# A change to a kernel

A Trainium2 kernel in Tile for eight cores. Each change is traced through the code before it is run; then its result is given, and at the end why.

## The inputs

From the reference program:

~~~python
kernel_name = 'mk_flamingo_gated_d1_seqx_r8_ebb956'
~~~

The reference program's inputs, by name, type and shape, before any split over the cores:

~~~text
x: bfloat16 [32, 100, 128]
ctx_1024: bfloat16 [32, 1444, 128]
g_xattn: bfloat16 [1]
g_ffn: bfloat16 [1]
L0_xattn_Wq: bfloat16 [128, 128]
L0_xattn_Wk: bfloat16 [128, 128]
L0_xattn_Wv: bfloat16 [128, 128]
L0_xattn_Wo: bfloat16 [128, 128]
L0_xattn_bo: bfloat16 [128]
L0_ffn_router_w: bfloat16 [8, 128]
L0_ffn_w1: bfloat16 [8, 128, 256]
L0_ffn_w2: bfloat16 [8, 256, 128]
~~~

## The kernel

This version passes the check below.

~~~python
import numpy as np
from concourse import bass, mybir
F32 = mybir.dt.float32
BF = mybir.dt.bfloat16
ALU = mybir.AluOpType
ACT = mybir.ActivationFunctionType
ENG = mybir.EngineType
CORES = ("core_a", "core_b", "hbm")
NB, T, D, E = 4, 100, 128, 8
NK = 448
def input_shard_spec():
    return {"x": (CORES, None, None), "ctx_1024": (CORES, None, None)}
def kernel(tc, ins, outs):
    nc = tc.nc
    x, ctx, out = ins["x"], ins["ctx_1024"], outs[0]
    SCALE = float(1.0 / np.sqrt(np.float32(8)))
    uid = [0]
    with (
        tc.sbuf_pool(name="sb", bufs=1) as sb,
        tc.psum_pool(name="ps", bufs=1) as ps,
        tc.manual_schedule(engines={ENG.PE, ENG.Activation, ENG.DVE, ENG.Pool, ENG.SP}),
    ):
        def bank(k, shape, dt=F32, nb=1):
            uid[0] += 1
            n = int(np.prod(shape[1:]))
            t = ps.tile(
                [128, nb * (512 if dt == F32 else 1024)], dt, offset=2048 * k, name=f"b{k}_{uid[0]}"
            )
            v = t[0 : shape[0], 0:n]
            if len(shape) == 3:
                v = v.rearrange("p (a b) -> p a b", a=shape[1])
            elif len(shape) == 4:
                v = v.rearrange("p (a b c) -> p a b c", a=shape[1], b=shape[2])
            return v
        def S(shape, dt, nm):
            return sb.tile(shape, dt, name=nm)
        xt = S([T, 2, 2, D], BF, "xt")
        nc.sync.dma_start(
            out=xt[:].rearrange("p h j d -> p h (j d)"),
            in_=x.rearrange("b t d -> (b t d)").rearrange("(h p f) -> p h f", h=2, p=T),
        )
        ct = S([T, 4, D], BF, "ct")
        nc.scalar.dma_start(
            out=ct[:].rearrange("q r d -> q (r d)"),
            in_=ctx[:, 0:T, :].rearrange("b (p r) d -> b p (r d)", r=4),
        )
        wa = {n: S([D, D], BF, "wa" + n) for n in ["Wk", "Wq", "Wv", "Wo"]}
        nc.sync.dma_start(out=wa["Wk"][:], in_=ins["L0_xattn_Wk"][:, :])
        nc.sync.dma_start(out=wa["Wq"][:], in_=ins["L0_xattn_Wq"][:, :])
        nc.scalar.dma_start(out=wa["Wv"][:], in_=ins["L0_xattn_Wv"][:, :])
        gs = S([T, 2], BF, "gs")
        nc.sync.dma_start(out=gs[:, 0:1], in_=ins["g_xattn"][:].partition_broadcast(T))
        nc.sync.dma_start(out=gs[:, 1:2], in_=ins["g_ffn"][:].partition_broadcast(T))
        bo = S([T, D], BF, "bo")
        nc.sync.dma_start(out=bo[:], in_=ins["L0_xattn_bo"][:].partition_broadcast(T))
        rw = S([E, D], BF, "rw")
        nc.sync.dma_start(out=rw[:], in_=ins["L0_ffn_router_w"][:, :])
        nc.sync.dma_start(out=wa["Wo"][:], in_=ins["L0_xattn_Wo"][:, :])
        w1s = S([D, E, 256], BF, "w1s")
        nc.sync.dma_start(out=w1s[:], in_=ins["L0_ffn_w1"].rearrange("e d f -> d e f"))
        w2s = S([128, E, 2, D], BF, "w2s")
        nc.sync.dma_start(
            out=w2s[:].rearrange("p e c d -> p e (c d)"),
            in_=ins["L0_ffn_w2"].rearrange("e (p c) d -> p e (c d)", c=2),
        )
        scr = S([1, 2], F32, "scr")
        nc.vector.memset(scr[:], 0.0)
        nc.scalar.activation(scr[:, 1:2], scr[:, 0:1], ACT.Exp)
        identb = S([128, 128], BF, "identb")
        nc.gpsimd.memset(identb[:], 1.0)
        nc.gpsimd.affine_select(
            identb[:], identb[:], pattern=[[-1, 128]], compare_op=ALU.is_equal, fill=0.0, base=0, channel_multiplier=1
        )
        tri = S([128, 64], BF, "tri")
        nc.vector.memset(tri[:], 1.0)
        for hh in range(2):
            tv = tri[64 * hh : 64 * hh + 64, :]
            nc.gpsimd.affine_select(
                tv, tv, pattern=[[1, 64]], compare_op=ALU.is_ge, fill=0.0, base=0, channel_multiplier=-1
            )
        ntri = S([128, 36], BF, "ntri")
        nc.vector.memset(ntri[:], 0.0)
        for hh in range(2):
            tv = ntri[64 * hh : 64 * hh + 64, :]
            nc.gpsimd.affine_select(
                tv, tv, pattern=[[1, 36]], compare_op=ALU.is_ge, fill=-1e30, base=0, channel_multiplier=-1
            )
        hm3 = S([128, 4, 4], F32, "hm3")
        nc.vector.memset(hm3[:], 1.0)
        nc.gpsimd.affine_select(
            hm3[:], hm3[:], pattern=[[-32, 4], [-8, 4]], compare_op=ALU.is_ge, fill=0.0, base=0, channel_multiplier=1
        )
        nc.gpsimd.affine_select(
            hm3[:], hm3[:], pattern=[[32, 4], [8, 4]], compare_op=ALU.is_ge, fill=0.0, base=7, channel_multiplier=-1
        )
        mhalf = S([T, 1], F32, "mhalf")
        nc.vector.memset(mhalf[:], -0.5)
        identf = S([128, 128], F32, "identf")
        nc.vector.tensor_copy(identf[:], identb[:])
        hm = S([128, 4], F32, "hm")
        nc.vector.tensor_reduce(
            hm[:], hm3[:].rearrange("p g j -> p j g"), axis=mybir.AxisListType.X, op=ALU.max
        )
        ctT = S([D, NK], BF, "ctT")
        nc.vector.memset(ctT[:, 400:NK], 0.0)
        vx = S([128, 4, 16, 9], BF, "vx")
        nc.vector.memset(vx[:, :, :, 8:9], 1.0)
        pA = [[S([128, 828], BF, f"pA{h}{g}") for g in range(2)] for h in range(2)]
        pB = [[S([128, 288], BF, f"pB{h}{g}") for g in range(2)] for h in range(2)]
        for h in range(2):
            for g in range(2):
                nc.vector.memset(pA[h][g][:, 800:828], 0.0)
        hTs = [S([128, 2, 428], BF, f"hT{i}") for i in range(3)]
        for i in range(3):
            nc.vector.memset(hTs[i][:, :, 400:428], 0.0)
        def ln_stats(src, nm):
            st = S([T, 2, 6], F32, nm + "st")
            mv = S([T, 2, 2], F32, nm + "mv")
            ve = S([T, 2], F32, nm + "ve")
            rs = S([T, 2], F32, nm + "rs")
            for j in range(2):
                nc.vector.bn_stats(st[:, j, :], src[:, j, :])
            for j in range(2):
                nc.vector.bn_aggr(mv[:, j, :], st[:, j, :])
            nc.vector.tensor_scalar(ve[:], mv[:, :, 1], 1e-5, None, ALU.add)
            nc.gpsimd.tensor_tensor(rs[:], ve[:], mhalf[:].to_broadcast([T, 2]), ALU.pow)
            return mv, rs
        def ln_apply(dst, src, mv, rs):
            for j in range(2):
                nc.vector.tensor_scalar(
                    dst[:, j, :], src[:, j, :], mv[:, j, 0:1], rs[:, j : j + 1], ALU.subtract, ALU.mult
                )
        ln1 = [ln_stats(xt[:, h, :, :], f"l1{h}") for h in range(2)]
        pst = bank(0, [128, 4, T], BF)
        for r in range(4):
            nc.tensor.transpose(pst[:, r, :], ct[:, r, :], identb[0:T, 0:T])
        nc.scalar.copy(
            ctT[:, 0:400].rearrange("p (b q r) -> p r b q", b=4, r=4), pst.rearrange("p r (b q) -> p r b q", b=4)
        )
        def wtrans(n, k, eng):
            p = bank(k, [128, D], BF)
            nc.tensor.transpose(p, wa[n][:], identb[:])
            w = S([128, D], BF, n + "T")
            eng(w[:], p)
            return w[:]
        WkT = wtrans("Wk", 1, nc.scalar.copy)
        WqT = wtrans("Wq", 2, nc.scalar.copy)
        psk = bank(4, [128, NK])
        nc.tensor.matmul(psk, WkT, ctT[:], start=True, stop=True)
        kT = S([128, NK], BF, "kT")
        nc.scalar.copy(kT[:], psk)
        WvT = wtrans("Wv", 3, nc.scalar.copy)
        qx = [S([128, 2, 4, T], BF, f"qx{h}") for h in range(2)]
        xn = [S([T, 2, D], BF, f"xn{h}") for h in range(2)]
        def query_T(h, copy):
            px = bank(6, [128, 2, T], BF)
            for j in range(2):
                nc.tensor.transpose(px[:, j, :], xn[h][:, j, :], identb[0:T, 0:T])
            xnT = S([128, 2 * T], BF, f"xnT{h}")
            copy(xnT[:].rearrange("p (t j) -> p j t", j=2), px)
            return xnT
        def q_mm(xnT, k):
            psq = bank(k, [128, 2, T])
            nc.tensor.matmul(psq.rearrange("p b t -> p (b t)"), WqT, xnT[:], start=True, stop=True)
            return psq
        ln_apply(xn[0], xt[:, 0, :, :], *ln1[0])
        xnT0 = query_T(0, nc.vector.tensor_copy)
        q0a = q_mm(xnT0, 7)
        q0b = q_mm(xnT0, 2)
        psv = bank(5, [128, 2, 2, D])
        for hf in range(2):
            for ab in range(2):
                for bi in range(2):
                    k0 = (2 * hf + bi) * T + 64 * ab
                    nc.tensor.matmul(
                        psv[64 * bi : 64 * bi + 64, hf, ab, :], ctT[:, k0 : k0 + 64], WvT, start=True, stop=True
                    )
        for i in range(2):
            nc.vector.tensor_scalar(qx[0][:, :, i, :], q0a, hm[:, i : i + 1], None, ALU.mult)
        for i in range(2, 4):
            nc.scalar.mul(qx[0][:, :, i, :], q0b, hm[:, i : i + 1])
        tg = S([T, 2], F32, "tg")
        nc.scalar.activation(tg[:], gs[:], ACT.Tanh)
        nc.scalar.copy(vx[:, :, :, 0:8], psv.rearrange("p h a (n d) -> p (h a) n d", d=8))
        def stile(k):
            uid[0] += 1
            return ps.tile([128, 2, 512], F32, offset=2048 * k, name=f"s{uid[0]}")
        def scores(h, gp, which, k):
            s = stile(k)
            for gi in range(2):
                g = 2 * gp + gi
                r = slice(32 * g, 32 * g + 32)
                if which == 1:
                    nc.tensor.matmul(
                        s[:, gi, 0:144].rearrange("p (j t) -> p j t", j=4), identb[:],
                        ntri[:].unsqueeze(1).to_broadcast([128, 4, 36]), start=True, stop=False,
                    )
            for gi in range(2):
                g = 2 * gp + gi
                r = slice(32 * g, 32 * g + 32)
                for bi in range(2):
                    k0 = (2 * h + bi) * T
                    o = slice(64 * bi, 64 * bi + 64)
                    if which == 0:
                        nc.tensor.matmul(
                            s[o, gi, 0:400], kT[r, k0 : k0 + 64],
                            qx[h][r, bi, :, :].rearrange("p j t -> p (j t)"), start=True, stop=True,
                        )
                    else:
                        nc.tensor.matmul(
                            s[o, gi, 0:144], kT[r, k0 + 64 : k0 + 128], qx[h][r, bi, :, 64:T],
                            start=False, stop=True,
                        )
            return s
        def expo(h, gp, which, s):
            n = 400 if which == 0 else 144
            p = (pA if which == 0 else pB)[h][gp]
            nc.scalar.activation(
                p[:, 0 : 2 * n].rearrange("p (g f) -> p g f", g=2), s[:, :, 0:n], ACT.Exp, scale=SCALE
            )
        def mask(h, gp):
            v = pA[h][gp][:, 0:800].rearrange("p (g t) -> p g t", g=8)[:, :, 0:64]
            nc.vector.tensor_tensor(v, v, tri[:].unsqueeze(1).to_broadcast([128, 8, 64]), ALU.mult)
        def pv(h, gp, ab, y):
            for hh in range(8):
                hd = gp * 8 + hh
                for bi in range(2):
                    if ab == 0:
                        rr = slice(64 * bi, 64 * bi + 64)
                        nc.tensor.matmul(
                            y[:, bi, 9 * hd : 9 * hd + 9], pA[h][gp][rr, hh * T : hh * T + 128],
                            vx[rr, 2 * h, hd, :], start=(hd == 0), stop=False,
                        )
                    else:
                        rr = slice(64 * bi, 64 * bi + 36)
                        nc.tensor.matmul(
                            y[64:T, bi, 9 * hd : 9 * hd + 9], pB[h][gp][rr, hh * 36 : hh * 36 + 36],
                            vx[rr, 2 * h + 1, hd, :], start=False, stop=False,
                        )
        def pv_close(h, y):
            for bi in range(2):
                rr = slice(64 * bi, 64 * bi + 64)
                nc.tensor.matmul(
                    y[:, bi, 144:153], pA[h][0][rr, 0:128], vx[rr, 2 * h, 0, :], start=False, stop=True
                )
        rD = S([T, 2, 2, 16], F32, "rD")
        yn = [S([T, 2, D], BF, f"yn{h}") for h in range(2)]
        yT = [S([128, T, 2], BF, f"yT{h}") for h in range(2)]
        x1 = [S([T, 2, D], F32, f"x1{h}") for h in range(2)]
        x2 = [S([T, 2, D], BF, f"x2{h}") for h in range(2)]
        x2T = [S([128, 2, T], BF, f"x2T{h}") for h in range(2)]
        x1F = [S([128, 2, T], F32, f"x1F{h}") for h in range(2)]
        def norm_y(h, pyf):
            v = pyf[0:T, :, 0:144].rearrange("p b (h n) -> p b h n", n=9)
            nc.vector.reciprocal(rD[:, h, :, :], v[:, :, :, 8])
            nc.vector.tensor_tensor(
                yn[h][:].rearrange("p b (n d) -> p b n d", d=8), v[:, :, :, 0:8],
                rD[:, h, :, :].unsqueeze(3).to_broadcast([T, 2, 16, 8]), ALU.mult,
            )
        def y_T(h, k, copy):
            p = bank(k, [128, 2, T], BF)
            for bi in range(2):
                nc.tensor.transpose(p[:, bi, :], yn[h][:, bi, :], identb[0:T, 0:T])
            copy(yT[h][:].rearrange("p t j -> p (t j)"), p.rearrange("p b t -> p (b t)"))
        def wo(h, k):
            p = bank(k, [T, 2, D])
            for j in range(2):
                nc.tensor.matmul(p[:, j, :], yT[h][:, :, j], WoT, start=True, stop=True)
            return p
        def resid(h, p):
            nc.vector.scalar_tensor_tensor(x1[h][:], p, tg[:, 0:1], xb[:, h, :, :], ALU.mult, ALU.add)
        def x1_T(h, k, copy):
            p = bank(k, [128, 2, T])
            for j in range(2):
                nc.tensor.transpose(p[:, j, :], x1[h][:, j, :], identf[0:T, 0:T])
            copy(x1F[h][:], p)
        def x2_T(h, k, copy):
            p = bank(k, [128, 2, T], BF)
            for j in range(2):
                nc.tensor.transpose(p[:, j, :], x2[h][:, j, :], identb[0:T, 0:T])
            copy(x2T[h][:], p)
        wg = [S([T, 2, E], F32, f"wg{h}") for h in range(2)]
        rt = [dict(
            ls=S([T, 2, E], F32, f"ls{h}"), m8=S([T, 2, 8], F32, f"m8{h}"), dl=S([T, 2], F32, f"dl{h}"),
            th=S([T, 2], F32, f"th{h}"), s=S([T, 2, E], F32, f"s{h}"), q=S([T, 2, E], F32, f"q{h}"),
        ) for h in range(2)]
        bc = lambda ap: ap.to_broadcast([T, 2, E])
        def logits(h, k):
            lg = bank(k, [T, 2, E])
            for j in range(2):
                nc.tensor.matmul(lg[:, j, :], x1F[h][:, j, :], rwT[:], start=True, stop=True)
            return lg
        def router_a(h, lg, rs):
            r = rt[h]
            nc.vector.tensor_tensor(r["ls"][:], lg, bc(rs[:].unsqueeze(2)), ALU.mult)
            for j in range(2):
                nc.vector.max(r["m8"][:, j, :], r["ls"][:, j, :])
            nc.vector.tensor_tensor(r["dl"][:], r["m8"][:, :, 0], r["m8"][:, :, 1], ALU.subtract)
            nc.vector.tensor_tensor(r["q"][:], r["ls"][:], bc(r["m8"][:, :, 0:1]), ALU.is_equal)
            nc.vector.tensor_tensor(r["s"][:], r["ls"][:], bc(r["m8"][:, :, 1:2]), ALU.is_ge)
        def router_b(h):
            r = rt[h]
            nc.scalar.activation(r["th"][:], r["dl"][:], ACT.Tanh, scale=0.5)
            nc.vector.tensor_scalar(r["s"][:], r["s"][:], phg[:], None, ALU.mult)
            nc.vector.scalar_tensor_tensor(r["q"][:], r["q"][:], tg[:, 1:2], r["s"][:], ALU.mult, ALU.subtract)
        def router_c(h):
            r = rt[h]
            for j in range(2):
                nc.vector.scalar_tensor_tensor(
                    wg[h][:, j, :], r["q"][:, j, :], r["th"][:, j : j + 1], r["s"][:, j, :], ALU.mult, ALU.add
                )
        def mm1(h, ep):
            p = stile(2 * (ep % 2))
            for ei in range(2):
                for c in range(2):
                    nc.tensor.matmul(
                        p[:, ei, c * 200 : c * 200 + 200],
                        w1s[:, 2 * ep + ei, :].rearrange("p (f c) -> p c f", c=2)[:, c, :],
                        x2T[h][:].rearrange("p j t -> p (j t)"),
                        start=True, stop=True,
                    )
            return p
        def gelu(u, p):
            nc.scalar.activation(hTs[u % 3][:, :, 0:400], p[:, :, 0:400], ACT.Gelu)
        def mm2(u, ep):
            p = bank(4 + u % 2, [128, 2, 2, D])
            for ei in range(2):
                for j in range(2):
                    for c in range(2):
                        o = c * 200 + j * T
                        nc.tensor.matmul(
                            p[:, ei, j, :], hTs[u % 3][:, ei, o : o + 128], w2s[:, 2 * ep + ei, c, :],
                            start=(c == 0), stop=(c == 1),
                        )
            return p
        prod = [S([T, 2, 2, D], BF, f"prod{i}") for i in range(3)]
        accx = [S([T, 2, D], F32, f"accx{h}") for h in range(2)]
        ob = [S([T, 256], BF, f"ob{h}") for h in range(2)]
        def comb(u, h, ep, p):
            w = wg[h][:, :, 2 * ep : 2 * ep + 2].rearrange("p j e -> p e j").unsqueeze(3)
            nc.vector.tensor_tensor(prod[u % 3][:], p[0:T], w.to_broadcast([T, 2, 2, D]), ALU.mult)
        def acc(u, ep, pa):
            for ei in range(2):
                nc.tensor.matmul(
                    pa[:], identb[0:T, :], prod[u % 3][:, ei, :, :].rearrange("p j d -> p (j d)"),
                    start=(ep == 0 and ei == 0), stop=(ep == 2 and ei == 1),
                )
        def comb_last(h, p, pa):
            nc.vector.tensor_tensor(
                accx[h][:], x1[h][:], pa[0:T].rearrange("p (j d) -> p j d", j=2), ALU.add
            )
            for ei in range(2):
                e = 6 + ei
                for j in range(2):
                    dst = ob[h][:, j * D : j * D + D] if e == E - 1 else accx[h][:, j, :]
                    nc.vector.scalar_tensor_tensor(
                        dst, p[0:T, ei, j, :], wg[h][:, j, e : e + 1], accx[h][:, j, :], ALU.mult, ALU.add
                    )
        every = S([T, 2, 8, 256], BF, "every")
        def send(h):
            ev = every[:, h, :, :]
            with tc.collective(replica_groups=[list(range(8))], shared_outs=[ev], sems=1) as cc:
                (recv,) = cc.sems
                inc = cc.remote_dma_broadcast_einops(ev, ob[h][:], remote_sem=recv, repeat="R p f -> S p R f")
                cc.wait_inc(recv, inc, acquire=[ev])
            dst = out.rearrange("b t d -> (b t d)").rearrange("(r h p f) -> h p r f", r=8, h=2, p=T)
            nc.sync.dma_start(out=dst[h], in_=ev)
        a00 = scores(0, 0, 0, 0)
        nc.gpsimd.tensor_scalar(xn[1][:, 0, :], xt[:, 1, 0, :], ln1[1][0][:, 0, 0:1], ln1[1][1][:, 0:1], ALU.subtract, ALU.mult)
        nc.gpsimd.tensor_scalar(xn[1][:, 1, :], xt[:, 1, 1, :], ln1[1][0][:, 1, 0:1], ln1[1][1][:, 1:2], ALU.subtract, ALU.mult)
        expo(0, 0, 0, a00)
        xnT1 = query_T(1, nc.vector.tensor_copy)
        a01 = scores(0, 1, 0, 2)
        expo(0, 1, 0, a01)
        q1 = q_mm(xnT1, 7)
        qs1 = S([128, 2, T], BF, "qs1")
        nc.vector.tensor_copy(qs1[:], q1)
        b00 = scores(0, 0, 1, 4)
        expo(0, 0, 1, b00)
        for i in range(4):
            nc.vector.tensor_scalar(qx[1][:, :, i, :], qs1[:], hm[:, i : i + 1], None, ALU.mult)
        bt = S([T, D], F32, "bt")
        xb = S([T, 2, 2, D], F32, "xb")
        nc.gpsimd.tensor_scalar(bt[:], bo[:], tg[:, 0:1], None, ALU.mult)
        nc.gpsimd.tensor_tensor(
            xb[:].rearrange("p h j d -> p (h j) d"), bt[:].unsqueeze(1).to_broadcast([T, 4, D]),
            xt[:].rearrange("p h j d -> p (h j) d"), ALU.add,
        )
        b01 = scores(0, 1, 1, 0)
        expo(0, 1, 1, b01)
        mask(0, 0)
        y0 = stile(6)
        pv(0, 0, 0, y0)
        mask(0, 1)
        a10 = scores(1, 0, 0, 2)
        expo(1, 0, 0, a10)
        pv(0, 1, 0, y0)
        pv(0, 0, 1, y0)
        a11 = scores(1, 1, 0, 4)
        expo(1, 1, 0, a11)
        pv(0, 1, 1, y0)
        pv_close(0, y0)
        rst = S([E, 6], F32, "rst")
        rmv = S([E, 2], F32, "rmv")
        rwc = S([E, D], F32, "rwc")
        nc.vector.bn_stats(rst[:], rw[:])
        nc.vector.bn_aggr(rmv[:], rst[:])
        nc.vector.tensor_scalar(rwc[:], rw[:], rmv[:, 0:1], None, ALU.subtract)
        phg = S([T, 1], F32, "phg")
        nc.vector.tensor_scalar(phg[:], tg[:, 1:2], 0.5, None, ALU.mult)
        norm_y(0, y0)
        b10 = scores(1, 0, 1, 0)
        expo(1, 0, 1, b10)
        b11 = scores(1, 1, 1, 2)
        expo(1, 1, 1, b11)
        mask(1, 0)
        WoT = wtrans("Wo", 0, nc.vector.tensor_copy)
        y_T(0, 6, nc.vector.tensor_copy)
        mask(1, 1)
        o0 = wo(0, 7)
        resid(0, o0)
        y1 = stile(4)
        pv(1, 0, 0, y1)
        pv(1, 1, 0, y1)
        psr = bank(1, [128, E])
        nc.tensor.transpose(psr, rwc[:], identf[0:E, 0:E])
        rwT = S([D, E], F32, "rwT")
        nc.scalar.copy(rwT[:], psr)
        nc.scalar.activation(scr[:, 1:2], scr[:, 0:1], ACT.Gelu)
        x1_T(0, 6, nc.scalar.copy)
        l20 = ln_stats(x1[0], "l20")
        pv(1, 0, 1, y1)
        pv(1, 1, 1, y1)
        pv_close(1, y1)
        norm_y(1, y1)
        lg0 = logits(0, 7)
        ln_apply(x2[0], x1[0], *l20)
        x2_T(0, 6, nc.scalar.copy)
        units = [(h, ep) for h in range(2) for ep in range(4)]
        y_T(1, 4, nc.vector.tensor_copy)
        router_a(0, lg0, l20[1])
        o1 = wo(1, 5)
        resid(1, o1)
        pH = {0: mm1(*units[0])}
        gelu(0, pH[0])
        router_b(0)
        pH[1] = mm1(*units[1])
        router_c(0)
        x1_T(1, 7, nc.vector.tensor_copy)
        l21 = ln_stats(x1[1], "l21")
        gelu(1, pH[1])
        pW = {}
        pa = {}
        for u in range(8):
            h, ep = units[u]
            if u > 0 and u + 1 < 8:
                gelu(u + 1, pH[u + 1])
            pW[u] = mm2(u, ep)
            if u + 2 < 8:
                pH[u + 2] = mm1(*units[u + 2])
            if ep < 3:
                comb(u, h, ep, pW[u])
                if ep == 0:
                    uid[0] += 1
                    pa[h] = ps.tile([128, 256], F32, offset=2048 * (6 + h), name=f"pa{h}")
                acc(u, ep, pa[h])
            else:
                comb_last(h, pW[u], pa[h])
            if u == 0:
                lg1 = logits(1, 7)
                ln_apply(x2[1], x1[1], *l21)
                router_a(1, lg1, l21[1])
                x2_T(1, 7, nc.vector.tensor_copy)
            if u == 1:
                router_b(1)
                router_c(1)
            if u == 3:
                send(0)
        send(1)
~~~

## The check

Each version is built for the chip and then run in the instruction-level simulator with its race detector on. The run must end, and the outputs must be finite and agree with the reference within bounds. A version can fail by a data race, a semaphore race, a deadlock, NaN or inf, wrong values, a read of memory that it has not written, or a refusal by the build. The simulator fills memory that was never written with NaN and refuses most reads of bytes that still belong to an earlier tile. Tile gives a tile its slot at its first write; tiles of one tag take their slots in the order in which the code first writes them, while other ready work may be reordered; a deadlock over slots is found when the kernel is built.

## Change 1, to the kernel above

~~~diff
--- before.py
+++ after.py
@@ -63,6 +63,12 @@
             out=w2s[:].rearrange("p e c d -> p e (c d)"),
             in_=ins["L0_ffn_w2"].rearrange("e (p c) d -> p e (c d)", c=2),
         )
+        warm_in = S([128, 512], BF, "warm_in")
+        nc.vector.memset(warm_in[:], 0.0)
+        def warm(n, k):
+            w = bank(k, [128, 512])
+            for _ in range(n):
+                nc.tensor.matmul(w, warm_in[:, 0:128], warm_in[:], start=True, stop=True)
         scr = S([1, 2], F32, "scr")
         nc.vector.memset(scr[:], 0.0)
         nc.scalar.activation(scr[:, 1:2], scr[:, 0:1], ACT.Exp)
@@ -93,6 +99,19 @@
         nc.gpsimd.affine_select(
             hm3[:], hm3[:], pattern=[[32, 4], [8, 4]], compare_op=ALU.is_ge, fill=0.0, base=7, channel_multiplier=-1
         )
+        selg = S([128, 8, 128], BF, "selg")
+        nc.gpsimd.memset(selg[:], 1.0)
+        sv = selg[:].rearrange("p (a b) m -> p a b m", b=4)
+        nc.gpsimd.affine_select(
+            sv, sv, pattern=[[-4, 2], [-33, 4], [0, 128]], compare_op=ALU.is_equal, fill=0.0, base=0,
+            channel_multiplier=1,
+        )
+        wgp = [S([T, 2, 4, 32], BF, f"wgp{h}") for h in range(2)]
+        for h in range(2):
+            nc.gpsimd.memset(wgp[h][:], 0.0)
+        sts = S([T, 4, 2, 9], F32, "sts")
+        nc.vector.memset(sts[:], 0.0)
+        nc.vector.memset(sts[:, :, :, 8:9], 128.0 * 1e-5)
         mhalf = S([T, 1], F32, "mhalf")
         nc.vector.memset(mhalf[:], -0.5)
         identf = S([128, 128], F32, "identf")
@@ -113,43 +132,36 @@
         hTs = [S([128, 2, 428], BF, f"hT{i}") for i in range(3)]
         for i in range(3):
             nc.vector.memset(hTs[i][:, :, 400:428], 0.0)
-        def ln_stats(src, nm):
-            st = S([T, 2, 6], F32, nm + "st")
-            mv = S([T, 2, 2], F32, nm + "mv")
-            ve = S([T, 2], F32, nm + "ve")
-            rs = S([T, 2], F32, nm + "rs")
-            for j in range(2):
-                nc.vector.bn_stats(st[:, j, :], src[:, j, :])
-            for j in range(2):
-                nc.vector.bn_aggr(mv[:, j, :], st[:, j, :])
-            nc.vector.tensor_scalar(ve[:], mv[:, :, 1], 1e-5, None, ALU.add)
-            nc.gpsimd.tensor_tensor(rs[:], ve[:], mhalf[:].to_broadcast([T, 2]), ALU.pow)
-            return mv, rs
         def ln_apply(dst, src, mv, rs):
             for j in range(2):
                 nc.vector.tensor_scalar(
                     dst[:, j, :], src[:, j, :], mv[:, j, 0:1], rs[:, j : j + 1], ALU.subtract, ALU.mult
                 )
-        ln1 = [ln_stats(xt[:, h, :, :], f"l1{h}") for h in range(2)]
-        pst = bank(0, [128, 4, T], BF)
-        for r in range(4):
-            nc.tensor.transpose(pst[:, r, :], ct[:, r, :], identb[0:T, 0:T])
-        nc.scalar.copy(
-            ctT[:, 0:400].rearrange("p (b q r) -> p r b q", b=4, r=4), pst.rearrange("p r (b q) -> p r b q", b=4)
-        )
+        def ln_bn(src, i):
+            for j in range(2):
+                nc.vector.bn_stats(sts[:, i, j, 0:6], src[:, j, :])
+        def ln_agg(i):
+            mv = S([T, 2, 2], F32, f"mv{i}")
+            for j in range(2):
+                nc.vector.bn_aggr(mv[:, j, :], sts[:, i, j, :])
+            return mv
+        def ln_pow(mv, i):
+            rs = S([T, 2], F32, f"rs{i}")
+            nc.gpsimd.tensor_tensor(rs[:], mv[:, :, 1], mhalf[:].to_broadcast([T, 2]), ALU.pow)
+            return mv, rs
+        xc = [S([T, 2, D], BF, f"xc{h}") for h in range(2)]
+        def ln_center(h, src, mv):
+            for j in range(2):
+                nc.vector.tensor_scalar(xc[h][:, j, :], src[:, j, :], mv[:, j, 0:1], None, ALU.subtract)
+        def ln_scale(h, dst, rs):
+            for j in range(2):
+                nc.vector.tensor_scalar(dst[:, j, :], xc[h][:, j, :], rs[:, j : j + 1], None, ALU.mult)
         def wtrans(n, k, eng):
             p = bank(k, [128, D], BF)
             nc.tensor.transpose(p, wa[n][:], identb[:])
             w = S([128, D], BF, n + "T")
             eng(w[:], p)
             return w[:]
-        WkT = wtrans("Wk", 1, nc.scalar.copy)
-        WqT = wtrans("Wq", 2, nc.scalar.copy)
-        psk = bank(4, [128, NK])
-        nc.tensor.matmul(psk, WkT, ctT[:], start=True, stop=True)
-        kT = S([128, NK], BF, "kT")
-        nc.scalar.copy(kT[:], psk)
-        WvT = wtrans("Wv", 3, nc.scalar.copy)
         qx = [S([128, 2, 4, T], BF, f"qx{h}") for h in range(2)]
         xn = [S([T, 2, D], BF, f"xn{h}") for h in range(2)]
         def query_T(h, copy):
@@ -163,8 +175,34 @@
             psq = bank(k, [128, 2, T])
             nc.tensor.matmul(psq.rearrange("p b t -> p (b t)"), WqT, xnT[:], start=True, stop=True)
             return psq
-        ln_apply(xn[0], xt[:, 0, :, :], *ln1[0])
+        warm(6, 7)
+        pst = bank(0, [128, 4, T], BF)
+        for r in range(4):
+            nc.tensor.transpose(pst[:, r, :], ct[:, r, :], identb[0:T, 0:T])
+        nc.scalar.copy(
+            ctT[:, 0:400].rearrange("p (b q r) -> p r b q", b=4, r=4), pst.rearrange("p r (b q) -> p r b q", b=4)
+        )
+        ln_bn(xt[:, 0, :, :], 0)
+        ln10 = ln_pow(ln_agg(0), 0)
+        ln_bn(xt[:, 1, :, :], 1)
+        mv1 = ln_agg(1)
+        WkT = wtrans("Wk", 1, nc.vector.tensor_copy)
+        ln11 = ln_pow(mv1, 1)
+        WqT = wtrans("Wq", 2, nc.scalar.copy)
+        psk = bank(4, [128, NK])
+        nc.tensor.matmul(psk, WkT, ctT[:], start=True, stop=True)
+        kT = S([128, NK], BF, "kT")
+        nc.scalar.copy(kT[:], psk)
+        ln_apply(xn[0], xt[:, 0, :, :], *ln10)
         xnT0 = query_T(0, nc.vector.tensor_copy)
+        WvT = wtrans("Wv", 3, nc.scalar.copy)
+        ln_apply(xn[1], xt[:, 1, :, :], *ln11)
+        rst = S([E, 6], F32, "rst")
+        rmv = S([E, 2], F32, "rmv")
+        rwc = S([E, D], F32, "rwc")
+        rwT = S([D, E], F32, "rwT")
+        phg = S([T, 1], F32, "phg")
+        warm(1, 7)
         q0a = q_mm(xnT0, 7)
         q0b = q_mm(xnT0, 2)
         psv = bank(5, [128, 2, 2, D])
@@ -179,6 +217,8 @@
             nc.vector.tensor_scalar(qx[0][:, :, i, :], q0a, hm[:, i : i + 1], None, ALU.mult)
         for i in range(2, 4):
             nc.scalar.mul(qx[0][:, :, i, :], q0b, hm[:, i : i + 1])
+        xnT1 = query_T(1, nc.vector.tensor_copy)
+        nc.vector.bn_stats(rst[:], rw[:])
         tg = S([T, 2], F32, "tg")
         nc.scalar.activation(tg[:], gs[:], ACT.Tanh)
         nc.scalar.copy(vx[:, :, :, 0:8], psv.rearrange("p h a (n d) -> p (h a) n d", d=8))
@@ -250,11 +290,12 @@
         x2 = [S([T, 2, D], BF, f"x2{h}") for h in range(2)]
         x2T = [S([128, 2, T], BF, f"x2T{h}") for h in range(2)]
         x1F = [S([128, 2, T], F32, f"x1F{h}") for h in range(2)]
-        def norm_y(h, pyf):
-            v = pyf[0:T, :, 0:144].rearrange("p b (h n) -> p b h n", n=9)
-            nc.vector.reciprocal(rD[:, h, :, :], v[:, :, :, 8])
+        yv = lambda p: p[0:T, :, 0:144].rearrange("p b (h n) -> p b h n", n=9)
+        def norm_a(h, pyf):
+            nc.vector.reciprocal(rD[:, h, :, :], yv(pyf)[:, :, :, 8])
+        def norm_b(h, pyf):
             nc.vector.tensor_tensor(
-                yn[h][:].rearrange("p b (n d) -> p b n d", d=8), v[:, :, :, 0:8],
+                yn[h][:].rearrange("p b (n d) -> p b n d", d=8), yv(pyf)[:, :, :, 0:8],
                 rD[:, h, :, :].unsqueeze(3).to_broadcast([T, 2, 16, 8]), ALU.mult,
             )
         def y_T(h, k, copy):
@@ -279,9 +320,8 @@
             for j in range(2):
                 nc.tensor.transpose(p[:, j, :], x2[h][:, j, :], identb[0:T, 0:T])
             copy(x2T[h][:], p)
-        wg = [S([T, 2, E], F32, f"wg{h}") for h in range(2)]
         rt = [dict(
-            ls=S([T, 2, E], F32, f"ls{h}"), m8=S([T, 2, 8], F32, f"m8{h}"), dl=S([T, 2], F32, f"dl{h}"),
+            m8=S([T, 2, 8], F32, f"m8{h}"), dl=S([T, 2], F32, f"dl{h}"),
             th=S([T, 2], F32, f"th{h}"), s=S([T, 2, E], F32, f"s{h}"), q=S([T, 2, E], F32, f"q{h}"),
         ) for h in range(2)]
         bc = lambda ap: ap.to_broadcast([T, 2, E])
@@ -292,23 +332,49 @@
             return lg
         def router_a(h, lg, rs):
             r = rt[h]
-            nc.vector.tensor_tensor(r["ls"][:], lg, bc(rs[:].unsqueeze(2)), ALU.mult)
-            for j in range(2):
-                nc.vector.max(r["m8"][:, j, :], r["ls"][:, j, :])
-            nc.vector.tensor_tensor(r["dl"][:], r["m8"][:, :, 0], r["m8"][:, :, 1], ALU.subtract)
-            nc.vector.tensor_tensor(r["q"][:], r["ls"][:], bc(r["m8"][:, :, 0:1]), ALU.is_equal)
-            nc.vector.tensor_tensor(r["s"][:], r["ls"][:], bc(r["m8"][:, :, 1:2]), ALU.is_ge)
+            for j in range(2):
+                nc.vector.max(r["m8"][:, j, :], lg[:, j, :])
+            for j in range(2):
+                nc.vector.tensor_scalar(
+                    r["dl"][:, j : j + 1], r["m8"][:, j, 0:1], r["m8"][:, j, 1:2], rs[:, j : j + 1],
+                    ALU.subtract, ALU.mult,
+                )
+            nc.vector.tensor_tensor(r["s"][:], lg, bc(r["m8"][:, :, 1:2]), ALU.is_ge)
+            nc.vector.tensor_tensor(r["q"][:], lg, bc(r["m8"][:, :, 0:1]), ALU.is_equal)
+            nc.vector.scalar_tensor_tensor(r["q"][:], r["q"][:], 2.0, r["s"][:], ALU.mult, ALU.subtract)
         def router_b(h):
             r = rt[h]
             nc.scalar.activation(r["th"][:], r["dl"][:], ACT.Tanh, scale=0.5)
-            nc.vector.tensor_scalar(r["s"][:], r["s"][:], phg[:], None, ALU.mult)
-            nc.vector.scalar_tensor_tensor(r["q"][:], r["q"][:], tg[:, 1:2], r["s"][:], ALU.mult, ALU.subtract)
         def router_c(h):
             r = rt[h]
+            b4 = lambda ap: ap.unsqueeze(1).to_broadcast([T, 4, E])
             for j in range(2):
                 nc.vector.scalar_tensor_tensor(
-                    wg[h][:, j, :], r["q"][:, j, :], r["th"][:, j : j + 1], r["s"][:, j, :], ALU.mult, ALU.add
+                    wgp[h][:, j, :, 0:E], b4(r["q"][:, j, :]), r["th"][:, j : j + 1], b4(r["s"][:, j, :]),
+                    ALU.mult, ALU.add,
                 )
+        wgT = [S([128, 2 * T], BF, f"wgT{h}") for h in range(2)]
+        def gate_T(h, k, copy):
+            p = bank(k, [128, 2, T], BF)
+            for j in range(2):
+                nc.tensor.transpose(
+                    p[:, j, :], wgp[h][:, j, :, :].rearrange("p g e -> p (g e)"), identb[0:T, 0:T]
+                )
+            copy(wgT[h][:], p.rearrange("p j t -> p (j t)"))
+        def gate_bc(h, a):
+            s = stile(4)
+            for b in range(4):
+                r = slice(32 * b, 32 * b + 32)
+                nc.tensor.matmul(
+                    s[:, b // 2, (b % 2) * 200 : (b % 2) * 200 + 200], selg[r, 4 * a + b, :], wgT[h][r, :],
+                    start=True, stop=True,
+                )
+            return s
+        gb = [S([128, E, 200], BF, f"gb{h}") for h in range(2)]
+        def gate_evac(h, a, s):
+            nc.scalar.copy(
+                gb[h][:, 4 * a : 4 * a + 4, :].rearrange("p (k e) t -> p k (e t)", k=2), s[:, :, 0:400]
+            )
         def mm1(h, ep):
             p = stile(2 * (ep % 2))
             for ei in range(2):
@@ -322,40 +388,27 @@
             return p
         def gelu(u, p):
             nc.scalar.activation(hTs[u % 3][:, :, 0:400], p[:, :, 0:400], ACT.Gelu)
-        def mm2(u, ep):
-            p = bank(4 + u % 2, [128, 2, 2, D])
-            for ei in range(2):
-                for j in range(2):
-                    for c in range(2):
+        def gate(u, src, ei=(0, 1)):
+            n = len(ei)
+            v = hTs[u % 3][:, ei[0] : ei[0] + n, 0:400].rearrange("p e (c t) -> p e c t", c=2)
+            g = src.unsqueeze(2).to_broadcast([128, n, 2, 200])
+            nc.vector.tensor_tensor(v, v, g, ALU.mult)
+        def mm2(u, pa, ei=(0, 1)):
+            h, ep = units[u]
+            for i in ei:
+                for c in range(2):
+                    for j in range(2):
                         o = c * 200 + j * T
                         nc.tensor.matmul(
-                            p[:, ei, j, :], hTs[u % 3][:, ei, o : o + 128], w2s[:, 2 * ep + ei, c, :],
-                            start=(c == 0), stop=(c == 1),
+                            pa[:, j, :], hTs[u % 3][:, i, o : o + 128], w2s[:, 2 * ep + i, c, :],
+                            start=(ep == 0 and i == 0 and c == 0 and j == 0),
+                            stop=(ep == 3 and i == 1 and c == 1),
                         )
-            return p
-        prod = [S([T, 2, 2, D], BF, f"prod{i}") for i in range(3)]
-        accx = [S([T, 2, D], F32, f"accx{h}") for h in range(2)]
         ob = [S([T, 256], BF, f"ob{h}") for h in range(2)]
-        def comb(u, h, ep, p):
-            w = wg[h][:, :, 2 * ep : 2 * ep + 2].rearrange("p j e -> p e j").unsqueeze(3)
-            nc.vector.tensor_tensor(prod[u % 3][:], p[0:T], w.to_broadcast([T, 2, 2, D]), ALU.mult)
-        def acc(u, ep, pa):
-            for ei in range(2):
-                nc.tensor.matmul(
-                    pa[:], identb[0:T, :], prod[u % 3][:, ei, :, :].rearrange("p j d -> p (j d)"),
-                    start=(ep == 0 and ei == 0), stop=(ep == 2 and ei == 1),
-                )
-        def comb_last(h, p, pa):
-            nc.vector.tensor_tensor(
-                accx[h][:], x1[h][:], pa[0:T].rearrange("p (j d) -> p j d", j=2), ALU.add
-            )
-            for ei in range(2):
-                e = 6 + ei
-                for j in range(2):
-                    dst = ob[h][:, j * D : j * D + D] if e == E - 1 else accx[h][:, j, :]
-                    nc.vector.scalar_tensor_tensor(
-                        dst, p[0:T, ei, j, :], wg[h][:, j, e : e + 1], accx[h][:, j, :], ALU.mult, ALU.add
-                    )
+        def final(h, pa):
+            nc.vector.scalar_tensor_tensor(
+                ob[h][:].rearrange("p (j d) -> p j d", j=2), pa[0:T], phg[:], x1[h][:], ALU.mult, ALU.add
+            )
         every = S([T, 2, 8, 256], BF, "every")
         def send(h):
             ev = every[:, h, :, :]
@@ -365,11 +418,9 @@
                 cc.wait_inc(recv, inc, acquire=[ev])
             dst = out.rearrange("b t d -> (b t d)").rearrange("(r h p f) -> h p r f", r=8, h=2, p=T)
             nc.sync.dma_start(out=dst[h], in_=ev)
+        warm(2, 3)
         a00 = scores(0, 0, 0, 0)
-        nc.gpsimd.tensor_scalar(xn[1][:, 0, :], xt[:, 1, 0, :], ln1[1][0][:, 0, 0:1], ln1[1][1][:, 0:1], ALU.subtract, ALU.mult)
-        nc.gpsimd.tensor_scalar(xn[1][:, 1, :], xt[:, 1, 1, :], ln1[1][0][:, 1, 0:1], ln1[1][1][:, 1:2], ALU.subtract, ALU.mult)
         expo(0, 0, 0, a00)
-        xnT1 = query_T(1, nc.vector.tensor_copy)
         a01 = scores(0, 1, 0, 2)
         expo(0, 1, 0, a01)
         q1 = q_mm(xnT1, 7)
@@ -379,6 +430,12 @@
         expo(0, 0, 1, b00)
         for i in range(4):
             nc.vector.tensor_scalar(qx[1][:, :, i, :], qs1[:], hm[:, i : i + 1], None, ALU.mult)
+        warm(2, 6)
+        b01 = scores(0, 1, 1, 0)
+        expo(0, 1, 1, b01)
+        WoT = wtrans("Wo", 6, nc.vector.tensor_copy)
+        mask(0, 0)
+        mask(0, 1)
         bt = S([T, D], F32, "bt")
         xb = S([T, 2, 2, D], F32, "xb")
         nc.gpsimd.tensor_scalar(bt[:], bo[:], tg[:, 0:1], None, ALU.mult)
@@ -386,94 +443,114 @@
             xb[:].rearrange("p h j d -> p (h j) d"), bt[:].unsqueeze(1).to_broadcast([T, 4, D]),
             xt[:].rearrange("p h j d -> p (h j) d"), ALU.add,
         )
-        b01 = scores(0, 1, 1, 0)
-        expo(0, 1, 1, b01)
-        mask(0, 0)
+        a10 = scores(1, 0, 0, 2)
+        expo(1, 0, 0, a10)
+        a11 = scores(1, 1, 0, 4)
+        expo(1, 1, 0, a11)
+        b10 = scores(1, 0, 1, 0)
+        expo(1, 0, 1, b10)
         y0 = stile(6)
         pv(0, 0, 0, y0)
-        mask(0, 1)
-        a10 = scores(1, 0, 0, 2)
-        expo(1, 0, 0, a10)
         pv(0, 1, 0, y0)
+        b11 = scores(1, 1, 1, 2)
+        expo(1, 1, 1, b11)
         pv(0, 0, 1, y0)
-        a11 = scores(1, 1, 0, 4)
-        expo(1, 1, 0, a11)
         pv(0, 1, 1, y0)
         pv_close(0, y0)
-        rst = S([E, 6], F32, "rst")
-        rmv = S([E, 2], F32, "rmv")
-        rwc = S([E, D], F32, "rwc")
-        nc.vector.bn_stats(rst[:], rw[:])
+        nc.scalar.activation(scr[:, 1:2], scr[:, 0:1], ACT.Gelu)
         nc.vector.bn_aggr(rmv[:], rst[:])
+        nc.vector.tensor_scalar(phg[:], tg[:, 1:2], 0.5, None, ALU.mult)
         nc.vector.tensor_scalar(rwc[:], rw[:], rmv[:, 0:1], None, ALU.subtract)
-        phg = S([T, 1], F32, "phg")
-        nc.vector.tensor_scalar(phg[:], tg[:, 1:2], 0.5, None, ALU.mult)
-        norm_y(0, y0)
-        b10 = scores(1, 0, 1, 0)
-        expo(1, 0, 1, b10)
-        b11 = scores(1, 1, 1, 2)
-        expo(1, 1, 1, b11)
         mask(1, 0)
-        WoT = wtrans("Wo", 0, nc.vector.tensor_copy)
-        y_T(0, 6, nc.vector.tensor_copy)
         mask(1, 1)
-        o0 = wo(0, 7)
-        resid(0, o0)
+        norm_a(0, y0)
+        norm_b(0, y0)
         y1 = stile(4)
         pv(1, 0, 0, y1)
         pv(1, 1, 0, y1)
-        psr = bank(1, [128, E])
-        nc.tensor.transpose(psr, rwc[:], identf[0:E, 0:E])
-        rwT = S([D, E], F32, "rwT")
-        nc.scalar.copy(rwT[:], psr)
-        nc.scalar.activation(scr[:, 1:2], scr[:, 0:1], ACT.Gelu)
-        x1_T(0, 6, nc.scalar.copy)
-        l20 = ln_stats(x1[0], "l20")
         pv(1, 0, 1, y1)
         pv(1, 1, 1, y1)
         pv_close(1, y1)
-        norm_y(1, y1)
-        lg0 = logits(0, 7)
-        ln_apply(x2[0], x1[0], *l20)
+        psr = bank(1, [128, E])
+        nc.tensor.transpose(psr, rwc[:], identf[0:E, 0:E])
+        y_T(0, 0, nc.scalar.copy)
+        norm_a(1, y1)
+        norm_b(1, y1)
+        nc.vector.tensor_copy(rwT[:], psr)
+        o0 = wo(0, 2)
+        resid(0, o0)
+        y_T(1, 3, nc.scalar.copy)
+        o1 = wo(1, 6)
+        x1_T(0, 7, nc.scalar.copy)
+        ln_bn(x1[0], 2)
+        mv20 = ln_agg(2)
+        mv20, rs20 = ln_pow(mv20, 2)
+        ln_center(0, x1[0], mv20)
+        resid(1, o1)
+        lg0 = logits(0, 4)
+        x1_T(1, 5, nc.scalar.copy)
+        ln_scale(0, x2[0], rs20)
         x2_T(0, 6, nc.scalar.copy)
+        router_a(0, lg0, rs20)
+        router_b(0)
         units = [(h, ep) for h in range(2) for ep in range(4)]
-        y_T(1, 4, nc.vector.tensor_copy)
-        router_a(0, lg0, l20[1])
-        o1 = wo(1, 5)
-        resid(1, o1)
         pH = {0: mm1(*units[0])}
+        ln_bn(x1[1], 3)
+        mv21 = ln_agg(3)
+        mv21, rs21 = ln_pow(mv21, 3)
+        router_c(0)
+        gate_T(0, 6, nc.scalar.copy)
+        pH[1] = mm1(*units[1])
+        ln_center(1, x1[1], mv21)
+        lg1 = logits(1, 7)
         gelu(0, pH[0])
-        router_b(0)
-        pH[1] = mm1(*units[1])
-        router_c(0)
-        x1_T(1, 7, nc.vector.tensor_copy)
-        l21 = ln_stats(x1[1], "l21")
+        s0 = gate_bc(0, 0)
         gelu(1, pH[1])
-        pW = {}
-        pa = {}
-        for u in range(8):
-            h, ep = units[u]
-            if u > 0 and u + 1 < 8:
-                gelu(u + 1, pH[u + 1])
-            pW[u] = mm2(u, ep)
-            if u + 2 < 8:
-                pH[u + 2] = mm1(*units[u + 2])
-            if ep < 3:
-                comb(u, h, ep, pW[u])
-                if ep == 0:
-                    uid[0] += 1
-                    pa[h] = ps.tile([128, 256], F32, offset=2048 * (6 + h), name=f"pa{h}")
-                acc(u, ep, pa[h])
-            else:
-                comb_last(h, pW[u], pa[h])
-            if u == 0:
-                lg1 = logits(1, 7)
-                ln_apply(x2[1], x1[1], *l21)
-                router_a(1, lg1, l21[1])
-                x2_T(1, 7, nc.vector.tensor_copy)
-            if u == 1:
-                router_b(1)
-                router_c(1)
-            if u == 3:
-                send(0)
+        pa = [ps.tile([128, 2, D], F32, offset=2048 * (6 + h), name=f"pa{h}") for h in range(2)]
+        gs0 = lambda k: s0[:, k, 0:400].rearrange("p (e t) -> p e t", e=2)
+        gbs = lambda h, ep: gb[h][:, 2 * ep : 2 * ep + 2, :]
+        ln_scale(1, x2[1], rs21)
+        gate(0, gs0(0))
+        pH[2] = mm1(*units[2])
+        router_a(1, lg1, rs21)
+        router_b(1)
+        x2_T(1, 7, nc.scalar.copy)
+        gate(1, gs0(1))
+        gelu(2, pH[2])
+        pH[3] = mm1(*units[3])
+        mm2(0, pa[0])
+        router_c(1)
+        s1 = gate_bc(0, 1)
+        gate_evac(0, 1, s1)
+        gate_T(1, 7, nc.scalar.copy)
+        mm2(1, pa[0])
+        gelu(3, pH[3])
+        pH[4] = mm1(*units[4])
+        gate(2, gbs(0, 2))
+        s2 = gate_bc(1, 0)
+        gate_evac(1, 0, s2)
+        mm2(2, pa[0])
+        pH[5] = mm1(*units[5])
+        gelu(4, pH[4])
+        gate(3, gbs(0, 3))
+        s3 = gate_bc(1, 1)
+        mm2(3, pa[0])
+        final(0, pa[0])
+        send(0)
+        gate(4, gbs(1, 0))
+        pH[6] = mm1(*units[6])
+        gelu(5, pH[5])
+        gate_evac(1, 1, s3)
+        mm2(4, pa[1])
+        gate(5, gbs(1, 1))
+        pH[7] = mm1(*units[7])
+        gelu(6, pH[6])
+        mm2(5, pa[1])
+        gate(6, gbs(1, 2))
+        mm2(6, pa[1])
+        for i in range(2):
+            nc.scalar.activation(hTs[1][:, i, 0:400], pH[7][:, i, 0:400], ACT.Gelu)
+            gate(7, gb[1][:, 6 + i : 7 + i, :], (i,))
+            mm2(7, pa[1], (i,))
+        final(1, pa[1])
         send(1)
~~~

### Trace

1. The diff, hunk by hunk.
- `warm_in` and `warm(n, k)`: a new SBUF tile, and dummy matmuls into bank k.
- `selg` [128,8,128], `wgp` [T,2,4,32] per half, `sts` [T,4,2,9]: constants from Pool and DVE.
- `ln_stats` is split into `ln_bn`, `ln_agg`, `ln_pow`; `ln_center`, `ln_scale` are new, with `xc` in BF.
- The front end is reordered over banks 0 to 7; `rst`, `rmv`, `rwc`, `rwT`, `phg` are allocated earlier.
- `xnT1` and the `bn_stats` of `rw` move up.
- `norm_y` is split in two; `ls` and `wg` vanish; router formulas change.
- New `wgT`, `gate_T`, `gate_bc` (banks 4 and 5), `gb`, `gate_evac`.
- `comb`, `acc`, `comb_last` give way to `gate`, an accumulating `mm2` into `pa`, and `final`.
- `xn[1]` leaves Pool; attention, residual and MoE are reordered, with the MoE loop unrolled over banks 0 to 7.

2. Warm-ups. `nc.vector.memset(warm_in[:], 0.0)` writes all 512 columns before the first `warm(6, 7)`. One output is 512 fp32, exactly 2 KiB. Nothing reads it. In bank 7 the order is warm, `px` (bank 6, no contact), warm, `q0a`. `warm(2, 3)` follows the `WvT` evacuation of bank 3 and precedes `a01` in banks 2 and 3. `warm(2, 6)` precedes `WoT` in bank 6 and then `y0` in 6 and 7. All these writers are full-row matmuls on one in-order engine, and the tile dependencies cover the evacuations.

3. Does the nine-element aggregate contain unwritten bytes? `nc.vector.memset(sts[:], 0.0)` covers everything, and column 8 then gets 128e-5. `bn_stats` fills columns 0:6. If the triples are count, mean and summed squared deviation, the third has count 0 and adds 128e-5/128 = 1e-5 to the variance, which replaces the removed `1e-5` add. The Trainium skill does not say how the triples are laid out; a zero count beside 128 samples gives no zero divisor in the total. `ln_pow` then reads `mv[:, :, 1]`, written by both trips of `ln_agg`.

4. Is `selg` right? The condition is p - 4a - 33b = 0. For a=0, b=0 the one is at p=0; for a=0, b=3 at p=99; for a=1, b=3 at p=103. With slice `32 * b`, the row inside is 4a+b, which is the expert index. `wgp` carries experts 0:8 in each of four groups of 32, and the rest is memset to zero. After `gate_T`, partition 32g+e holds expert e. The selection is arithmetically right, and K=32 slices start at 0, 32, 64, 96.

5. Router algebra. The old weight was (q·tg − 0.5·tg·s)·th + 0.5·tg·s, which is 0.5·tg·((2q−s)·th + s). The new code stores 2q−s, computes `wgp` as q·th+s, and `final` multiplies by `phg` = 0.5·tg. `dl` now gets `rs` as a second pointer scalar, of the same fp32 dtype. Comparing raw `lg` instead of scaled values keeps the ordering because `rs` is positive. Values agree.

6. `mm2` accumulation. `pa` is 256 fp32 in one bank. The order for unit 0 is i=0, c=0, j=0 with start, then j=1 without. The first clears the written-bits of the whole bank, so j=1 overwrites its columns and later trips add. A middle trip, ep=2, has no start; the last, ep=3, i=1, c=1, stops. The top slice is o=300, reaching 428, and columns 400:428 of `hTs` are memset. No stale read there.

7. Buffer rotation. `gelu(3)` writes `hTs[0]` after `mm2(0)`; `gelu(4)` writes `hTs[1]` after `mm2(1)`; `gelu(5)` writes `hTs[2]` after `mm2(2)`; the final loop writes `hTs[1]` after `mm2(4)`. `pH[2]` takes banks 0 and 1 after `gelu(0)`, `pH[5]` banks 2 and 3 after `gelu(3)`, and `pH[7]` the same after `gelu(5)`. Each is in code order.

8. Does `pa[1]` in bank 7 clash with `x2_T(1, 7)` and `gate_T(1, 7)`? `pa` is named earlier, but its first write is `mm2(4, pa[1])`, after both evacuations, and a slot is given at first write. `pa[0]` in bank 6 likewise follows `gate_T(0, 6)`. `lg1` in bank 7 is read by `router_a(1, ...)` before `x2_T(1, 7)`.

9. Moved attention. `mask(0, 0)` and `mask(0, 1)` precede every `pv(0, ...)`; `mask(1, 0)` and `mask(1, 1)` precede `pv(1, ...)`. `y1` takes banks 4 and 5 after `expo(1, 1, 0, a11)`. `rwT` is copied before `lg0`; `WoT` before `wo(0, 2)`; `phg` before `final`. These close by their positions.

10. `gate_bc` on the array. The lines are `r = slice(32 * b, 32 * b + 32)` and output `s[:, b // 2, (b % 2) * 200 : ...]`. With `stile(4)`:
- b=0: rows 0-31, bank 4, columns 0:200, all 128 partitions.
- b=1: rows 32-63, bank 4, columns 200:400, all 128 partitions.
- b=2: rows 64-95, bank 5, columns 0:200.
- b=3: rows 96-127, bank 5, columns 200:400.
Do b=0 and b=1 run at once? The Trainium skill's TensorE page has small-K matmuls in distinct row groups run concurrently, starting about 4 ns apart, against 200 columns of streaming. Both write bank 4 in all four quadrants.

11. Does disjointness of columns or queue order close it? The PSUM page of the Trainium skill says different row tiles may not access one bank at the same time, that software must synchronise them, and that two such writes into one bank and quadrant raise a collision at 4 or more fp32 columns; here there are 200. Queue order on TensorE is all that Tile supplies directly between two of its instructions that write one tile, and that does not suffice across row tiles. Both outputs are in the same tile `s`, with no instruction of another engine between b=0 and b=1 to cause a wait.

12. Comparison with the older row-tiled code. `scores` uses rows 32g but writes `s[o, gi, ...]`, so each row group has its own bank. `pv` uses rows 64·bi and bank `y[:, bi, ...]`. Both give each row tile a separate bank; `gate_bc` puts two in one, on all of its four calls.

13. Forecast. Values, shapes and tile lifetimes hold as traced. The one open fault is two unordered TensorE writes from row tiles 0 and 32 into bank 4 (and 64 and 96 into bank 5), first met in `s0 = gate_bc(0, 0)`. It does not depend on data or on a lucky schedule. The remaining doubt is whether the detector models row-tile concurrency. The expected failure is a PSUM bank conflict.

Verdict before the run: it fails with a data race (chance of passing: 27 in 100).

### Result

The version failed with a data race.

~~~text
concourse.bass_interp.WorkerRaceCondition: Worker process crashed during simulation: 1 (exit code 1), 2 (exit code 1), 3 (exit code 1), 4 (exit code 1), 5 (exit code 1), 6 (exit code 1), 7 (exit code 1), 8 (exit code 1)
Worker 1 raised bass_rust.PsumBankConflict: PSUM bank conflict (core 0): PE WRITE(s40_614) and the earlier PE WRITE(s40_614) both use PSUM bank 4, partitions 0-31, and nothing orders them: the earlier instruction is PE instruction #465 and engine PE is only synchronized with PE instructions through #453. PSUM collision: two Tensor Engine matmuls from different row tiles (stationary operands at SBUF partitions 0 and 32, tiling mode 32x128) write the same PSUM bank quadrant (partitions 0-127 and 0-127) without ordering. The PE array runs different row tiles of one tiling mode concurrently; on tr [cut]
Prior Instruction I-615 :  PE Matmult wait:S[Activation_88]>=25 out=[dt.float32@s40_614_set:[[1024, 128], [1, 200]]] in=[dt.bfloat16@wgT0_301_set:[[200, 32], [1, 200]], dt.bfloat16@selg_149_set:[[1024, 32], [1, 128]]] start_tensor_calc=True stop_tensor_calc=True tile_size=(32, 128) tile_position=(0, 0) ldweights=False  layer=timed_kernel
Current Instruction I-616 :  PE Matmult out=[dt.float32@s40_614_set+200:[[1024, 128], [1, 200]]] in=[dt.bfloat16@wgT0_301_set+6400:[[200, 32], [1, 200]], dt.bfloat16@selg_149_set+32896:[[1024, 32], [1, 128]]] start_tensor_calc=True stop_tensor_calc=True tile_size=(32, 128) tile_position=(32, 0) ldweights=False  layer=timed_kernel
Prior Instruction Traceback:
File "kernel.py", line 507, in kernel
s0 = gate_bc(0, 0)
File "kernel.py", line 368, in gate_bc
nc.tensor.matmul(
~~~

## Trying a fix

Steps 10 and 11 found it: I-615 (b=0, tile_position (0, 0)) and I-616 (b=1, (32, 0)) both write s40 in bank 4. One full-row tile suffices, because each selg column block holds its single nonzero row at 4a+33b; this also cures b=2 and b=3.

~~~diff
--- before.py
+++ after.py
@@ -365,7 +365,6 @@
             s = stile(4)
             for b in range(4):
-                r = slice(32 * b, 32 * b + 32)
                 nc.tensor.matmul(
-                    s[:, b // 2, (b % 2) * 200 : (b % 2) * 200 + 200], selg[r, 4 * a + b, :], wgT[h][r, :],
+                    s[:, b // 2, (b % 2) * 200 : (b % 2) * 200 + 200], selg[:, 4 * a + b, :], wgT[h][:],
                     start=True, stop=True,
                 )
~~~

All four matmuls now use 128 rows, so no two row tiles meet in banks 4 or 5. Each sum has one nonzero term, row 4a+33b of wgT, which holds expert 4a+b; the other 127 terms are zero times finite data, since wgp is fully memset. No space is added. Code after gate_bc has not run yet, and no output has been compared: the gated bf16 accumulation and the nine-element variance could still give wrong values. Chance of passing: 85 in 100.

The patched version stopped with an error in the simulator.

~~~text
concourse.bass_interp.WorkerFailure: Worker process crashed during simulation: 1 (exit code 1), 2 (exit code 1), 3 (exit code 1), 4 (exit code 1), 5 (exit code 1), 6 (exit code 1), 7 (exit code 1), 8 (exit code 1)
Worker 1 raised RuntimeError: I-717: start=False matmul into pa0_620 outside an open accumulation group in that PSUM bank (none started, already stopped, or the data belongs to another group): missing start=True?
(The other workers' errors are in this exception's `raised`, and on stderr.)
~~~

### A second try, on top of the first

The first fault is gone: the run passes gate_bc, and a fault that it hid shows. The message says that I-717, a matmul with start=False into pa0, finds no open accumulation group in its bank. Counting tiles and instructions on from s40_614 and I-615 makes mm2(3, pa[0]) I-710 to I-717. I-716 is i=1, c=1, j=0 and I-717 is i=1, c=1, j=1. The change's `stop=(ep == 3 and i == 1 and c == 1)` ignores j, so I-716 closes the group that both halves of pa share, and I-717 arrives after it. The repair tried here is to stop only at the final matmul, j=1. A start on j=1 at I-717 would discard its sum. The same line serves pa[1]; pv_close already stops once per bank.

~~~diff
--- before.py
+++ after.py
@@ -402,5 +402,5 @@
                             pa[:, j, :], hTs[u % 3][:, i, o : o + 128], w2s[:, 2 * ep + i, c, :],
                             start=(ep == 0 and i == 0 and c == 0 and j == 0),
-                            stop=(ep == 3 and i == 1 and c == 1),
+                            stop=(ep == 3 and i == 1 and c == 1 and j == 1),
                         )
         ob = [S([T, 256], BF, f"ob{h}") for h in range(2)]
~~~

The group in each pa bank now opens at ep=0, i=0, c=0, j=0 and closes at the 32nd matmul, so every start=False matmul falls inside it. In the last unit mm2 runs once per expert, and only i=1 stops. Reading after one stop follows the y tiles, where pv_close stops on other columns. No tile or ordering changes. Left open are final, both sends and the values with gates applied in bf16. Chance of passing: 88 in 100.

The patched version passed the check.

The passing run confirms both patches together. `stop` now closes each `pa` group on its last matmul, which cures the malformed group, though on trn2 the flag has no observable effect, so a chip (not run) would compute the same sums with or without it. The first edit gives up the 32-row tiles and any overlap between them; the four copies in `wgp` stay, though each expert's row is taken from one.

## Why change 1 failed

The rule of the race stands in the message and in the Trainium skill's PSUM page: different row tiles of one tiling mode run concurrently and may not write one bank and quadrant unordered. Disjoint columns do not help, and queue order is not enough across row tiles. Before the change there was no `gate_bc`: `comb` and `comb_last` applied the gates on the Vector engine.

The second fault has its own rule: a group is open from its start to its stop, and in the simulator a `start=False` matmul like I-717, after the stop and with no new start in the same bank and on the same partitions, is refused. The earlier `mm2` gave each `p[:, ei, j, :]` its own start at c=0 and stop at c=1. The new one opens a single group for both j.

On a chip the two differ. The race would do harm: the same page measured error 1004 from 4 fp32 columns up, and here there are 200. The early stop would not, since that page finds that the stop mark leaves the written-bits as they are.

The trace in hindsight. Steps 10 and 11 decided the first fault, with the right pair, bank and rule; the result settles step 13's doubt whether the detector models row-tile concurrency.

Step 13 is false in "The one open fault". Step 6 quoted the stop condition, "the last, ep=3, i=1, c=1, stops", but did not ask that condition about j. It holds for both j=0 and j=1, so the group closes one matmul early. The first run stopped before that point and hid it.

Step 2 is false in "All these writers are full-row matmuls": `a01` comes from 32-row slices (`r = slice(32 * g, 32 * g + 32)`) and `y0` from 64-row slices (`rr = slice(64 * bi, 64 * bi + 64)`). The warm calls in front of them stayed as they were, and the patched version passed.

These numbers recount correctly: `selg` rows 99 and 103, the top slice 300 to 428, and four `gate_bc` calls. Step 3 rested on a guess about the `bn_stats` triples; the patched version keeps that code, and its outputs are within the bounds.

To carry over. When a change adds matmuls with stationary slices at different 32-row starts, list the PSUM bank and quadrants of each output: two row tiles of one tiling mode that share a bank and a quadrant need an ordering other than the TensorE queue, even with disjoint columns. When several loops feed one accumulation group, test start and stop against every loop variable: in each bank and quadrant, each must hold for exactly one matmul, the first and the last.
